# A change to a kernel

A Trainium2 kernel in raw Bass. Each change is traced through the code before it is run; then its result is given, and at the end why.

## The inputs

From the reference program:

~~~python
kernel_name = 'mk_xattn_ffn_d4_seqx_r8_d6fe4b'
~~~

The reference program's inputs, by name, type and shape:

~~~text
x: float32 [16, 56, 128]
ctx_1024: float32 [16, 1500, 128]
mask_BxS2_bk0: bool [16, 1500]
L0_xattn_Wq: float32 [128, 128]
L0_ffn_Wg: float32 [128, 8]
L0_ffn_bg: float32 [8]
L0_ffn_W1: float32 [8, 128, 512]
L0_ffn_b1: float32 [8, 512]
L0_ffn_W2: float32 [8, 512, 128]
L0_ffn_b2: float32 [8, 128]
L1_xattn_Wq1: float32 [128, 128]
L1_xattn_Wk1: float32 [128, 128]
L1_xattn_Wv1: float32 [128, 128]
L1_xattn_Wq2: float32 [128, 128]
L1_xattn_Wk2: float32 [128, 128]
L1_xattn_Wv2: float32 [128, 128]
L1_xattn_fc1_w: float32 [128, 128]
L1_xattn_fc1_b: float32 [128]
L1_xattn_fc2_w: float32 [128, 128]
L1_xattn_fc2_b: float32 [128]
L1_xattn_ln1_g: float32 [128]
L1_xattn_ln1_b: float32 [128]
L1_xattn_ln2_g: float32 [128]
L1_xattn_ln2_b: float32 [128]
L1_xattn_ln3_g: float32 [128]
L1_xattn_ln3_b: float32 [128]
L1_ffn_w_gate: float32 [384, 128]
L1_ffn_w_up: float32 [384, 128]
L1_ffn_w_down: float32 [128, 384]
L2_xattn_Wq: float32 [128, 1024]
L2_xattn_bq: float32 [1024]
L2_xattn_Wv: float32 [128, 1024]
L2_xattn_bv: float32 [1024]
L2_xattn_Wfc: float32 [1152, 128]
L2_xattn_bfc: float32 [128]
L2_xattn_gamma: float32 [128]
L2_xattn_beta: float32 [128]
L2_ffn_Win: float32 [128, 64]
L2_ffn_bin_: float32 [64]
L2_ffn_W1: float32 [64, 16]
L2_ffn_b1: float32 [64, 16]
L2_ffn_W2: float32 [64, 16]
L2_ffn_b2: float32 [64]
L2_ffn_Wout: float32 [64, 128]
L2_ffn_bout: float32 [128]
L3_xattn_W_Q: float32 [128, 128]
L3_xattn_b_Q: float32 [128]
L3_xattn_W_K: float32 [128, 128]
L3_xattn_b_K: float32 [128]
L3_xattn_W_V: float32 [128, 128]
L3_xattn_b_V: float32 [128]
L3_xattn_W_O: float32 [128, 128]
L3_xattn_b_O: float32 [128]
L3_ffn_router_w: float32 [128, 8]
L3_ffn_w1: float32 [8, 128, 512]
L3_ffn_b1: float32 [8, 512]
L3_ffn_w2: float32 [8, 512, 128]
L3_ffn_b2: float32 [8, 128]
L3_ffn_gamma: float32 [8, 128]
L3_ffn_beta: float32 [8, 128]
~~~

## The kernel

This version passes the check below. Parts that the changes do not touch are left out, as marked.

~~~python
from contextlib import ExitStack
import numpy as np
import concourse.bass as bass
from concourse import mybir
F32 = mybir.dt.float32
F32R = mybir.dt.float32r
I32 = mybir.dt.int32
U8 = mybir.dt.uint8
ALU = mybir.AluOpType
ACT = mybir.ActivationFunctionType
X_AXIS = mybir.AxisListType.X
XY_AXES = mybir.AxisListType.XY
BATCH, TOK, D = 16, 56, 128
PAIRS = BATCH // 2
HALF = 64
KEYS = 1500
CHUNK = 125
CHUNKS = KEYS // CHUNK
BANKS = 3
BANK_KEYS = KEYS // BANKS
HEADS = 16
# ... lines 22 to 30 left out
M2, INNER = 64, 16
NEG = -3.0e38
HALF_TOK = BATCH // 2 * TOK
SETS = 4
# ... lines 35 to 41 stand in the diff
        self.eng, self.sem, self.n, self.base = eng, sem, 0, 0
    def __call__(self, ins):
        self.n += 1
        ins.then_inc(self.sem, 1)
# ... lines 46 to 48 left out
def wait_for(eng, sem, count):
    if not (isinstance(count, int) and count == 0):
        eng.wait_ge(sem, count)
# ... lines 52 to 66 left out
def live(known, lag, total):
    return known is None or lag <= known < total + lag
class Stack:
# ... lines 70 to 72 left out
    def sem(self, ctx, name):
        sem = ctx.enter_context(self.nc.semaphore(f"{self.stage}_{name}"))
# ... lines 75 to 90 left out
    def sb(self, ctx, name, shape, dt=F32):
        return ctx.enter_context(self.nc.sbuf_tensor(f"{self.stage}_{name}", shape, dt))
# ... lines 93 to 101 left out
        chain(v.scalar_tensor_tensor(out=out, in0=tt, scalar=1.5, in1=out, op0=ALU.add, op1=ALU.mult))
def layer_norm(v, chain, dst, src, w, eps, ready=None):
    stats, mv, rstd, work = w
    for t in range(PAIRS):
        last = v.bn_stats(stats[:, t, :], src[:, t, :])
# ... lines 107 to 111 left out
    for t in range(PAIRS):
        last = v.tensor_scalar(dst[:, t, :], src[:, t, :], mv[:, t, 0:1], rstd[:, t:t + 1],
# ... lines 114 to 120 left out
class Kernel(Stack):
# ... lines 122 to 172 left out
    def local_attention(self, stage, self_keys, load_ahead=None):
        nc, t = self.nc, self.t
        self.stage = stage
        X, XN, ident, blockm, PS = self.X, self.XN, self.ident, self.blockm, self.PS
        scale = 1.0 / np.sqrt(8.0) if self_keys else 1.0 / np.sqrt(float(D))
        with ExitStack() as ctx:
# ... lines 179 to 182 left out
            S = self.sb(ctx, "S", [128, PAIRS, 128])
# ... lines 184 to 219 left out
            def _(pe):
# ... lines 221 to 223 left out
                for k in range(2):
# ... lines 225 to 227 left out
                    mm.then_inc(xt_ps, 1)
# ... lines 229 to 252 left out
                for k in range(2):
# ... lines 254 to 257 left out
                    mm.then_inc(o_ps, 1)
# ... lines 259 to 265 left out
            def _(act):
                act.wait_ge(fold_ps, 1)
                act.copy(fold[:, :], PS[:, 7, 0:128]).then_inc(fold_in, 1)
                for k in range(2):
                    act.wait_ge(xt_ps, k + 1)
                    act.copy(flat(XT)[:, 512 * k:512 * k + 512], PS[:, k, :]).then_inc(xt_in, 1)
# ... lines 272 to 276 left out
                for k in range(2):
                    act.wait_ge(pt_ps, k + 1)
                    act.copy(flat(PT)[:, 512 * k:512 * k + 512], PS[:, k, :]).then_inc(pt_in, 1)
                for k in range(2):
                    act.wait_ge(o_ps, k + 1)
                    act.copy(flat(OT)[:, 512 * k:512 * k + 512], PS[:, 2 + k, :]).then_inc(o_in, 1)
            @block.vector
            def _(v):
# ... lines 285 to 312 left out
                v.tensor_tensor(S[:, :, :], S[:, :, :], red[:, 0, :].unsqueeze(2).to_broadcast([128, PAIRS, 128]),
                                ALU.subtract).then_inc(s_ready, 1)
# ... lines 315 to 332 left out
    def moe(self, stage, final):
        nc, t = self.nc, self.t
        self.stage = stage
        X, XN, ident, PS = self.X, self.XN, self.ident, self.PS
        W1, W2 = (t["L3_ffn_w1"], t["L3_ffn_w2"]) if final else (t["L0_ffn_W1"], t["L0_ffn_W2"])
        B1 = t["b1T3"] if final else t["b1T0"]
        with ExitStack() as ctx:
# ... lines 340 to 397 left out
            def _(pe):
                pe.wait_ge(w_in, 16 * SETUP_DMAS)
                for k in range(2):
# ... lines 401 to 403 left out
                    mm.then_inc(xt_ps, 1)
# ... lines 405 to 459 left out
            def _(act):
                for k in range(2):
                    act.wait_ge(xt_ps, k + 1)
                    act.copy(flat(XT)[:, 512 * k:512 * k + 512], PS[:, k, :]).then_inc(xt_in, 1)
                for k in range(2):
                    act.copy(flat(XTh)[:, 512 * k:512 * k + 512], PS[:, k, :]).then_inc(xth_in, 1)
# ... lines 466 to 580 left out
    def gates(self, v, chain, logits, lg, red, G, l_ready, p_ready, final, bias):
        shape = [128, PAIRS, EXPERTS]
        wide = lambda r: r.unsqueeze(2).to_broadcast(shape)
        L, cand, best, L2, P, less = (lg[:, k, :, :] for k in range(6))
# ... lines 585 to 590 left out
        for k, (src, hit) in enumerate(((L, best), (L2, cand))):
# ... lines 592 to 651 left out
    def cross_attention(self, w, col, row, gb, cT, c, w_in, cT_in, c_in, load_features, load_keys,
# ... lines 653 to 655 left out
        X, XN, ident, PS = self.X, self.XN, self.ident, self.PS
        scale = 1.0 / float(np.sqrt(8.0))
        with ExitStack() as ctx:
# ... lines 659 to 663 left out
            P = [self.sb(ctx, f"P{s}", [128, KEYS]) for s in range(2)]
# ... lines 665 to 676 left out
            inv_in, kidx_in = self.sem(ctx, "inv_in"), self.sem(ctx, "kidx_in")
# ... lines 678 to 878 left out
    def quantised_ffn(self, WQ):
        nc, t = self.nc, self.t
        self.stage = "l1q"
        X, XN, ident, PS = self.X, self.XN, self.ident, self.PS
# ... lines 883 to 994 left out
    def unit_ffn(self):
        nc, t = self.nc, self.t
        self.stage = "l2f"
        X, XN, ident, PS = self.X, self.XN, self.ident, self.PS
# ... lines 999 to 1010 left out
            S = self.sb(ctx, "S", [128, PAIRS * 128])
# ... lines 1012 to 1089 left out
    def head_attention(self, stage, J, weights, padded):
# ... lines 1091 to 1093 left out
        with ExitStack() as whole:
            QP = self.sb(whole, "QP", [128, BATCH * ROWS])
# ... lines 1096 to 1100 left out
            heads = lambda g: QP[:, :].rearrange("p (b h q) -> p b h q", b=BATCH, h=HEADS)[
# ... lines 1102 to 1104 left out
            def load_context(sp, b):
                one = bass.ds(b, 1)
                sp.dma_start(cT[:, :], t["ctxT"][one].rearrange("a d k -> d (a k)")).then_inc(raw_in, 16)
                sp.dma_start(c[:, :].rearrange("k (c d) -> k c d", d=D), t["ctx_1024"][one].rearrange(
                    "a (c k) d -> k (a c) d", k=CHUNK)).then_inc(raw_in, 16)
# ... lines 1110 to 1118 left out
    def fold_heads(self, stage, J, scale, QP, CH, cout, wx, XT, heads, tokens, weights,
# ... lines 1120 to 1122 left out
        X, XN, ident, PS = self.X, self.XN, self.ident, self.PS
        query_out = weights.get("query_out")
        with ExitStack() as ctx:
# ... lines 1126 to 1135 left out
            (w_in, b_ps, b_in, wide_in, c_in, xn_ready, xt_ps, xt_in, q_ps, q_in, step, ql_ps) = (
                self.sem(ctx, n) for n in ("w_in", "b_ps", "b_in", "wide_in", "c_in", "xn_ready", "xt_ps",
# ... lines 1138 to 1143 left out
            def _(sp):
# ... lines 1145 to 1150 left out
                for k, name in enumerate(("wk", "woT", "bq", "bv")):
                    src = weights[name] if k < 2 else weights[name].partition_broadcast(128)
                    sp.dma_start(wide[:, k, :], src).then_inc(wide_in, 16)
                load_context(sp, 0)
            @block.tensor
            def _(pe):
# ... lines 1157 to 1165 left out
                for k in range(2):
# ... lines 1167 to 1169 left out
                    mm.then_inc(xt_ps, 1)
# ... lines 1171 to 1182 left out
            def queries(eng, n):
                dst = heads(n % 2)[:, :, n // 2, :]
                src = PS[:, 4 + n % 4, 0:HALF_TOK].rearrange("p (b q) -> p b q", q=TOK)
                return dst, src
            @block.scalar
            def _(act):
                for g in range(8):
# ... lines 1190 to 1192 left out
                    act.copy(dst, PS[:, g, :]).then_inc(b_in, 1)
                for k in range(2):
                    act.wait_ge(xt_ps, k + 1)
                    if query_out is not None:
                        act.copy(flat(XT)[:, 512 * k:512 * k + 512], PS[:, 2 + k, :])
                    act.copy(flat(XTh)[:, 512 * k:512 * k + 512], PS[:, 2 + k, :]).then_inc(xt_in, 1)
                act.wait_ge(c_in, 1)
                for n in range(0, 2 * HEADS, 2):
                    act.wait_ge(q_ps, n + 1)
                    dst, src = queries(act, n)
# ... lines 1203 to 1205 left out
            def _(v):
# ... lines 1207 to 1217 left out
                for g in range(4):
                    v.wait_ge(b_in, g + 1)
                    v.tensor_tensor(BHl[:, 512 * g:512 * g + 512], PS[:, g, :],
                                    BHh[:, 512 * g:512 * g + 512], ALU.subtract).then_inc(bl_in, 1)
                for k in range(2):
                    v.wait_ge(xt_in, k + 1)
                    v.tensor_tensor(flat(XTl)[:, 512 * k:512 * k + 512], PS[:, 2 + k, :],
                                    flat(XTh)[:, 512 * k:512 * k + 512], ALU.subtract).then_inc(xtl_in, 1)
                for n in range(1, 2 * HEADS, 2):
                    v.wait_ge(q_ps, n + 1)
                    dst, src = queries(v, n)
                    v.tensor_scalar(dst, src, scale, cq[:, n // 2:n // 2 + 1], ALU.mult, ALU.add
                                    ).then_inc(ql_ps, 1)
    def attend(self, stage, QP, QH, QL, padded, cT, c, raw_in, load_context):
        nc, t = self.nc, self.t
        self.stage = stage + "att"
        ident, PS = self.ident, self.PS
        with ExitStack() as ctx:
            cTh, cTl = (self.sb(ctx, n, [128, 2, KEYS], F32R) for n in ("cTh", "cTl"))
            cc = self.sb(ctx, "cc", [CHUNK, 2, CHUNKS, 2, D], F32R)
            P = [self.sb(ctx, f"P{s}", [128, KEYS]) for s in range(2)]
# ... lines 1239 to 1245 left out
            (high_in, split, split_step, q_in, e_ps, top_in, p_in, pn_in, pt_ps, hi_in, lo_in,
             o_ps, pair_in, single_in, inv_in, mask_in) = (self.sem(ctx, n) for n in (
# ... lines 1248 to 1254 left out
            LAG, BT = 4, BATCH_TILES
            UNROLL = 2 * BT
# ... lines 1257 to 1267 left out
            def bank(j):
# ... lines 1269 to 1285 left out
            def _(g):
                chain = Chain(g, split_step)
                def low_part(slot, k):
                    half = slice(k % 2 * (KEYS // 2), (k % 2 + 1) * (KEYS // 2))
                    some = slice(k % 2 * (CHUNKS // 2), (k % 2 + 1) * (CHUNKS // 2))
# ... lines 1291 to 1297 left out
                def split_query(n, m):
# ... lines 1299 to 1303 left out
                    g.tensor_tensor(QL[m % 2][:, :], QP[:, at], QH[m % 2][:, :], ALU.subtract).then_inc(q_in, 1)
# ... lines 1305 to 1321 left out
            def _(pe):
                def one(n, u, known):
# ... lines 1324 to 1346 left out
                    if live(known, back, TILES):
# ... lines 1348 to 1379 left out
                        if chunks[-1] == CHUNKS - 1:
                            mm.then_inc(o_ps, size)
                run_steps(pe, TILES, LAG, UNROLL, one)
            @block.scalar
            def _(act):
                def high_part(slot, k):
                    if k == 0:
                        act.copy(cTh[:, slot, :], cT[:, :]).then_inc(high_in, 1)
                    else:
                        act.copy(cc[:, slot, :, 0, :], c[:, :].rearrange("k (c d) -> k c d", d=D)
                                 ).then_inc(high_in, 1)
                def mask_part(slot):
                    act.activation(maskb[:, :], mask8[slot][:, :], ACT.Copy, scale=NEG).then_inc(mask_in, 1)
                def one(n, u, known):
                    s, s1 = u % 2, (u + 1) % 2
                    if live(known, 1, TILES):
                        u1 = (u - 1) % UNROLL
                        if known is None or known - 1 - place_free(u1) >= 0:
                            act.wait_ge(o_ps, n - place_free(u1))
# ... lines 1399 to 1403 left out
                    if live(known, 0, TILES):
                        act.wait_ge(top_in, n + 1)
                        if known is None or known >= 2:
                            act.wait_ge(pt_ps, 3 * n - 3)
                            act.wait_ge(inv_in, n - 1)
                        Pv = P[s][:, :].rearrange("p (b k) -> p b k", b=BANKS)
                        act.activation(Pv, Pv if padded else PS[:, 3 * s:3 * s + 3, 0:BANK_KEYS], ACT.Exp,
                                       bias=neg[:, s:s + 1], accum_out=total[:, s:s + 1]).then_inc(p_in, 1)
                    back, size, chunks = piece(u)
                    if size == 2 and chunks[0] > 0 and live(known, back, TILES):
                        a = (u - back) % UNROLL
                        act.wait_ge(o_ps, n - back + 2)
# ... lines 1416 to 1418 left out
                        else:
                            for j in range(2):
                                act.copy(QP[:, bass.ds((n - back + j) * 128, 128)],
                                         PS[:, bank(a), 128 - 128 * j:256 - 128 * j]).then_inc(pair_in, 1)
                    if padded and u % BT == BT - 1 and (known is None or known < TILES - BT):
                        act.wait_ge(mask_raw[1 - u // BT], n // UNROLL * 16 + 16 + 16 * (u // BT))
                        settle(act, self.passed)
                        mask_part(1 - u // BT)
                    if u % BT in (1, 3) and (known is None or known < TILES - BT):
                        b = n // BT
                        act.wait_ge(raw_in, 32 * b + 64)
                        if known is None or known >= BT:
                            act.wait_ge(e_ps if u % BT == 1 else o_ps, BT * b)
# ... lines 1432 to 1440 left out
            def _(v):
                def one(n, u, known):
                    s, s1 = u % 2, (u + 1) % 2
                    if live(known, 0, TILES):
                        v.wait_ge(e_ps, n + 1)
                        E = PS[:, 3 * s:3 * s + 3, 0:BANK_KEYS]
                        if padded:
# ... lines 1448 to 1456 left out
                            v.tensor_scalar(neg[:, s:s + 1], top[:, s:s + 1], -1.0, None,
                                            ALU.mult).then_inc(top_in, 1)
                        else:
                            v.tensor_reduce(neg[:, s:s + 1], E, XY_AXES, ALU.max, negate=True
                                            ).then_inc(top_in, 1)
# ... lines 1462 to 1469 left out
                    if live(known, 0, TILES):
                        v.wait_ge(p_in, n + 1)
                        v.reciprocal(inv[:, s:s + 1], total[:, s:s + 1]).then_inc(inv_in, 1)
                        v.wait_ge(inv_in, n + 1)
# ... lines 1474 to 1476 left out
                    if size == 1 and live(known, back, TILES):
                        v.wait_ge(o_ps, n - back + 1)
                        low = PS[:, bank((u - back) % UNROLL), 128:256]
                        v.tensor_copy(O[:, :], low).then_inc(o_low, 1)
                        v.wait_ge(o_low, (n - back + 1) // BT)
                        v.tensor_tensor(QP[:, bass.ds((n - back) * 128, 128)],
                                        PS[:, bank((u - back) % UNROLL), 0:128], O[:, :], ALU.add
                                        ).then_inc(single_in, 1)
                v.wait_ge(high_in, 1)
                v.tensor_tensor(cTl[:, 0, :], cT[:, :], cTh[:, 0, :], ALU.subtract).then_inc(split, 2)
                v.wait_ge(high_in, 2)
                v.tensor_tensor(cc[:, 0, :, 1, :], c[:, :].rearrange("k (c d) -> k c d", d=D),
                                cc[:, 0, :, 0, :], ALU.subtract).then_inc(split, 2)
                run_steps(v, TILES, LAG, UNROLL, one)
    def combine(self, stage, QP, CH, cout, wx, XT, heads, tokens, weights):
        nc, t = self.nc, self.t
        self.stage = stage + "comb"
        X, XN, ident, PS = self.X, self.XN, self.ident, self.PS
        query_out, norm = weights.get("query_out"), weights.get("norm")
        with ExitStack() as ctx:
# ... lines 1497 to 1509 left out
            def _(pe):
                for g in range(2):
# ... lines 1512 to 1514 left out
                    for h in range(HEADS):
                        mm = pe.matmul(z, CH[:, h, :], heads(g)[:, :, h, :],
# ... lines 1517 to 1534 left out
            def _(v):
# ... lines 1536 to 1539 left out
                if norm:
                    chain(v.tensor_copy(Z[:, :, :], zp))
                    layer_norm(v, chain, XN, Z, ln, 1e-5)
                    v.wait_ge(gb_in, 32)
                    self.affine(v, chain, XN, gb)
                    chain(v.tensor_tensor(X[:, :, :], X[:, :, :], XN[:, :, :], ALU.add))
                else:
                    chain(v.tensor_tensor(X[:, :, :], zp, X[:, :, :], ALU.add))
    def small_head_attention(self):
        t = self.t
        self.stage = "l3"
# ... lines 1551 to 1557 stand in the diff
    def attend_sets(self, OC, cout, WOS, wos_in):
        nc, t = self.nc, self.t
        self.stage = "l3att"
        X, XN, ident, PS = self.X, self.XN, self.ident, self.PS
        scale = 1.0 / float(np.sqrt(8.0))
        GROUPS = BATCH * SETS
        LAG, UNROLL = 5, 2 * SETS
        HROWS = SET_ROWS // 2
        ROWS17 = SETS * VCOLS
        with ExitStack() as ctx:
            QM = self.sb(ctx, "QM", [96 + BATCH, SETS * BATCH * TOK], F32R)
            Q3 = QM[0:96, :].rearrange("p (g b q) -> p g b q", g=SETS, b=BATCH)
            maskb = QM[96:96 + BATCH, 0:KEYS]
            QB = [self.sb(ctx, f"QB{s}", [99, SETS, SET_ROWS], F32R) for s in range(2)]
# ... lines 1572 to 1578 stand in the diff
            OB = self.sb(ctx, "OB", [SETS * VCOLS, SETS, SET_ROWS])
            BM = self.sb(ctx, "BM", [96, SETS])
            negm = self.sb(ctx, "negm", [HROWS, 2, 2])
            negs = self.sb(ctx, "negs", [HROWS, 2, 2, 3], F32R)
# ... lines 1583 to 1591 left out
            some = self.sb(early, "some", [BATCH, 2])
            somew = self.sb(early, "somew", [BATCH, 128])
            fcol = self.sb(early, "fcol", [128, BATCH])
# ... lines 1595 to 1610 stand in the diff
            ct_in = [self.sem(ctx, f"ct_in{s}") for s in range(2)]
            oc_in = self.sem(ctx, "oc_in")
            block = ctx.enter_context(nc.Block())
# ... lines 1614 to 1618 left out
            def _(sp):
# ... lines 1620 to 1633 left out
                one_row = lambda p, m: self.ones[0:p, 0:CHUNK].unsqueeze(1).to_broadcast([p, m, CHUNK])
                for s in range(2):
                    sp.dma_start(KS[s][97:99, :, :].bitcast(F32).rearrange("p g (c k) -> p (g c) k", k=CHUNK),
                                 one_row(2, SETS * CHUNKS)).then_inc(ones_in, 16)
# ... lines 1638 to 1640 left out
                def remap(b):
# ... lines 1642 to 1649 left out
                    for g in range(SETS):
                        for r, src, done in ((0, kh, kh_in), (1, kh, kh_in), (2, kl, kl_in)):
                            sp.wait_ge(done, BANKS * b + BANKS)
                            sp.dma_start(KS[s][32 * r:32 * r + 32, g, :].bitcast(F32),
                                         src[32 * g:32 * g + 32, :].bitcast(F32)).then_inc(ks_in[s][g], 16)
                def extract(b):
                    sp.wait_ge(o_in, SETS * (b + 1))
                    for h in range(SETS):
                        rows = slice(VCOLS * h, VCOLS * h + VCOLS)
                        sp.dma_start(OC[rows, b, :, :], OB[rows, :, TOK * h:TOK * h + TOK]
                                     ).then_inc(oc_in, 16)
# ... lines 1661 to 1667 stand in the diff
                                sp.dma_start(WOS[at:at + 8, :, :], t["L3_xattn_W_O"].rearrange(
                                    "(g h j) d -> h j g d", g=SETS, h=SETS)[h]).then_inc(wos_in, 16)
                    else:
                        extract(b - 1)
                    if b + 2 < BATCH:
                        sp.wait_ge(v_ps, BANKS * (b + 1))
# ... lines 1674 to 1679 left out
            def project_keys(pe, s, i, bank):
                pe.matmul(PS[:, bank, 0:BANK_KEYS], wk[:, :], cT[s][:, BANK_KEYS * i:BANK_KEYS * i + BANK_KEYS],
                          start=True, stop=True).then_inc(k_ps, 1)
            def project_values(pe, s, i, bank):
                for j in range(4):
                    at = CHUNK * (4 * i + j)
                    mm = pe.matmul(PS[0:CHUNK, bank, 128 * j:128 * j + 128], cT[s][:, at:at + CHUNK], wv[:, :],
                                   start=True, stop=True)
                mm.then_inc(v_ps, 1)
            @block.tensor
            def _(pe):
                pe.wait_ge(w_in, 48)
                pe.wait_ge(ct_in[0], 16)
                for i in range(BANKS):
                    project_keys(pe, 0, i, i)
                for i in range(BANKS):
                    project_values(pe, 0, i, 3 + i)
                for k in range(2):
                    pe.wait_ge(xn_ready, k + 1)
                    for j in range(4):
                        mm = pe.transpose(PS[:, 6 + k, 128 * j:128 * j + 128], XN[:, 4 * k + j, :], ident[:, :])
                    mm.then_inc(xt_ps, 1)
                pe.wait_ge(q_w_in, 16 * (3 + 3 * SETS + 3))
                pe.wait_ge(kl_in, 1)
# ... lines 1704 to 1712 left out
                def one(n, u, known):
                    b = n // SETS
                    def rows(half):
                        s, g = u // SETS, u % SETS
                        if half == 0:
                            pe.wait_ge(ks_in[s][g], n // UNROLL * 48 + 48)
                        if half == 0 and g == 0:
                            pe.wait_ge(mask_in[s], n // UNROLL * 16 + 16)
                            if known == 0:
                                pe.wait_ge(ones_in, 64)
                        if half == 0:
                            pe.wait_ge(qb_in, n + 1)
                        if known is None or known + half > 0:
                            pe.wait_ge(top_in, 2 * n + half)
                        for i in range(BANKS):
                            if i == 2 and half == 0:
                                if g > 0 and live(known, 1, GROUPS - SETS):
                                    pe.wait_ge(kl_in, b * BANKS + BANKS + g)
                                if g == 0 and live(known, 8, GROUPS):
                                    pe.wait_ge(inv_in, (n - SETS) // SETS)
# ... lines 1733 to 1736 left out
                        mm.then_inc(sr_ps, 1)
                    def turned(part):
                        s, g = (u - 1) % UNROLL // SETS, (u - 1) % SETS
                        if part == 0:
                            pe.wait_ge(m_in, n)
                            thirds = (n - 1) // SETS * BANKS + (BANKS, None, BANKS + 1, BANKS + 2)[g] if g != 1 else 0
                        if known is None or known - 1 + part > 0:
                            pe.wait_ge(p_in, 2 * n - 2 + part)
# ... lines 1745 to 1751 stand in the diff
                        mm.then_inc(st_ps, 1)
                    def maxima():
                        if known is None or known >= 3:
                            pe.wait_ge(o_in, n - 2)
                        pe.wait_ge(negs_in, n)
# ... lines 1757 to 1759 left out
                        mm.then_inc(t_ps, 1)
                    def values(chunks):
                        s, g = (u - 2) % UNROLL // SETS, (u - 2) % SETS
                        if chunks[0] == 0:
                            pe.wait_ge(m_in, n - 1)
                            if known is None or known >= 4:
                                pe.wait_ge(o_in, n - 3)
                            pe.wait_ge(vl_in, (n - 2) // SETS * BANKS + BANKS)
                        parts = 1 if chunks[0] < PART else 2
                        pe.wait_ge(pl_in, 2 * n - 4 + parts)
                        if parts == 1:
                            pe.wait_ge(p_in, 2 * n - 2)
# ... lines 1772 to 1781 stand in the diff
                                               start=first, stop=last)
                        if last:
                            mm.then_inc(o_ps, 1)
                    if live(known, 2, GROUPS):
                        values((0, 1, 2, 3))
                    if live(known, 1, GROUPS):
                        maxima()
                    if live(known, 0, GROUPS):
                        rows(0)
                    if live(known, 1, GROUPS):
                        turned(0)
                    if live(known, 2, GROUPS):
                        values((4, 5, 11))
                    if live(known, 0, GROUPS):
                        rows(1)
                    if live(known, 1, GROUPS):
                        turned(1)
                    if live(known, 2, GROUPS):
                        values((6, 7, 8, 9, 10))
                    g, more = u % SETS, known is None or known < GROUPS - SETS
                    if g < BANKS and more:
                        if g == 0:
                            pe.wait_ge(ct_in[1 - u // SETS], (b + 1) // 2 * 16 + 16)
                        pe.wait_ge(top_in, 2 * n + 2)
                        project_keys(pe, 1 - u // SETS, g, 2)
                    if g == 3 and live(known, 7, GROUPS):
                        if known is None or known < GROUPS:
                            pe.wait_ge(top_in, 2 * n + 2)
                        pe.wait_ge(oc_in, n // SETS * (16 * SETS))
                        pe.matmul(PS[0:ROWS17, 2, 0:SET_ROWS], SEL[:, :, :].rearrange("p h c -> p (h c)"),
                                  OC[:, bass.ds((n - SETS) // SETS, 1), :, :].rearrange("p b g q -> p (b g q)"),
                                  start=True, stop=True).then_inc(den_ps, 1)
                    if g >= 2 and more:
                        pe.wait_ge(p_in, 2 * n)
                        project_values(pe, 1 - u // SETS, g - 2, 5)
                    if g == 0 and (known is None or SETS <= known < GROUPS):
                        pe.wait_ge(p_in, 2 * n)
                        project_values(pe, u // SETS, 2, 5)
                run_steps(pe, GROUPS, LAG, UNROLL, one, peeled=1)
            def high_keys(act, b, i, bank):
                act.wait_ge(k_ps, b * BANKS + i + 1)
                act.activation(kh[:, BANK_KEYS * i:BANK_KEYS * i + BANK_KEYS], PS[:, bank, 0:BANK_KEYS],
                               ACT.Identity, bias=bk[:, 0:1]).then_inc(kh_in, 1)
            heads = lambda s, i: VS[s][:, 4 * i:4 * i + 4, :, :].rearrange(
                "p k g (h c) -> p (k g h) c", c=VCOLS)
            def values_out(act, b, s, i, bank):
# ... lines 1828 to 1835 stand in the diff
                act.copy(maskf[:, :], mask8[:, :]).then_inc(maskf_in, 1)
                act.wait_ge(w_in, 48)
                for i in range(BANKS):
                    high_keys(act, 0, i, i)
                act.wait_ge(cleared, 1)
                values_out(act, 0, 0, 0, 3)
                for k in range(2):
                    act.wait_ge(xt_ps, k + 1)
                    act.copy(flat(XT)[:, 512 * k:512 * k + 512], PS[:, 6 + k, :]).then_inc(xt_in, 1)
                for i in range(1, BANKS):
                    values_out(act, 0, 0, i, 3 + i)
                for n in range(2 * SETS):
                    act.wait_ge(t2_in, n + 1)
                    act.copy(queries(n), wide(t2[n % 2][:, :])).then_inc(qh_in, 1)
                def one(n, u, known):
                    b = n // SETS
                    s = (u - 1) % 2
                    def powers(part):
                        act.wait_ge(st_ps, 2 * n - 1 + part)
                        if part == 0 and (known is None or known >= 3):
                            act.wait_ge(o_ps, n - 2)
# ... lines 1857 to 1865 stand in the diff
                        if a % SETS == 0 and (known is None or known - 2 >= SETS):
                            act.wait_ge(oc_in, (n - 2) // SETS * (16 * SETS))
                        act.copy(OB[:, a % SETS, :], PS[0:SETS * VCOLS, 6 + u % 2, 0:SET_ROWS]
# ... lines 1869 to 1876 stand in the diff
                    if g < BANKS and more:
                        if g == 0:
                            for x in range(SETS):
                                act.wait_ge(ks_in[u // SETS][x], n // UNROLL * 48 + 48)
# ... lines 1881 to 1883 left out
                    if g == 0 and (known is None or SETS <= known < GROUPS):
                        values_out(act, b, u // SETS, 2, 5)
                run_steps(act, GROUPS, LAG, UNROLL, one, peeled=1)
            @block.gpsimd
            def _(g):
                chain = Chain(g, self.sem(ctx, "built"))
                ones = lambda s: VS[s][:, :, :, :].rearrange("p k g (h c) -> p (k g h) c", c=VCOLS)[
                    :, :, VCOLS - 1:VCOLS].bitcast(F32)
# ... lines 1892 to 1898 stand in the diff
                    rows = BM[32 * r:32 * r + 32, :]
                    chain(g.affine_select(out=rows, in_=rows, compare_op=ALU.is_ge, fill=0.0, base=0,
                                          pattern=[[-8, SETS]], channel_multiplier=1))
                    chain(g.affine_select(out=rows, in_=rows, compare_op=ALU.is_ge, fill=0.0, base=7,
                                          pattern=[[8, SETS]], channel_multiplier=-1))
# ... lines 1904 to 1913 stand in the diff
                                    ).then_inc(q3_in, 1)
                def block_queries(b, s, x):
                    g.tensor_tensor(
# ... lines 1917 to 1938 stand in the diff
                        block_queries(b + 1, 1 - u // SETS, x)
                    if live(known, 1, GROUPS):
# ... lines 1941 to 1948 stand in the diff
                chain = Chain(v, step)
                def low_keys(b, i, bank):
                    at = slice(BANK_KEYS * i, BANK_KEYS * i + BANK_KEYS)
# ... lines 1952 to 1957 stand in the diff
                chain(v.tensor_scalar(some[:, 1:2], some[:, 0:1], -1.0, 1.0, ALU.mult, ALU.add))
                v.tensor_copy(somew[:, :], some[:, 1:2].to_broadcast([BATCH, 128])).then_inc(some_in, 1)
                v.tensor_scalar(maskb[:, :], maskf[:, :], some[:, 1:2], HIDDEN, ALU.mult, ALU.mult
                                ).then_inc(maskb_in, 1)
                for i in range(BANKS):
# ... lines 1963 to 1967 left out
                def scaled(n):
# ... lines 1969 to 1971 left out
                    v.scalar_tensor_tensor(
                        out=wide(t2[n % 2][:, :]), in0=wide(PS[0:96, 6 + n % 2, 0:HALF_TOK]),
                        scalar=bq3[:, n // 2:n // 2 + 1],
                        in1=fcol[0:96, 8 * (n % 2):8 * (n % 2) + 8].unsqueeze(2).to_broadcast([96, 8, TOK]),
# ... lines 1976 to 1981 stand in the diff
                    if g > 0 and live(known, 1, GROUPS - SETS):
                        low_keys(b + 1, g - 1, 2)
                    if g == 0 and live(known, 8, GROUPS):
                        v.wait_ge(den_ps, (n - SETS) // SETS)
                        v.reciprocal(inv[:, :, :].rearrange("p g q -> p (g q)"), PS[0:ROWS17, 2, 0:SET_ROWS]
                                     ).then_inc(inv_in, 1)
                    if live(known, 1, GROUPS):
                        a = (u - 1) % UNROLL
# ... lines 1990 to 1995 stand in the diff
                                        ALU.max, negate=True).then_inc(top_in, 1)
                    if g == 0 and live(known, 8, GROUPS):
                        v.wait_ge(inv_in, (n - SETS) // SETS)
                        settle(v, self.passed)
                        on = OC[:, bass.ds((n - UNROLL) // SETS, 1), :, :].rearrange("p b g q -> p (b g) q")
                        v.tensor_tensor(on, on, inv[:, :, :], ALU.mult).then_inc(on_in, 1)
                    if live(known, 0, GROUPS):
                        v.wait_ge(sr_ps, 2 * n + 2)
                        v.tensor_reduce(negm[:, u % 2, 1:2], PS[0:HROWS, 0:3, 0:BANK_KEYS], XY_AXES,
                                        ALU.max, negate=True).then_inc(top_in, 1)
                        v.wait_ge(top_in, 2 * n + 2)
                        if known is None or known >= 2:
                            v.wait_ge(t_ps, n - 1)
                        v.tensor_copy(negs[:, u % 2, :, 1], negm[:, u % 2, :]).then_inc(nh_in, 1)
# ... lines 2010 to 2021 stand in the diff
        nc = self.nc
        self.stage = "l3comb"
        X, ident, PS = self.X, self.ident, self.PS
        with ExitStack() as ctx:
# ... lines 2026 to 2033 left out
            def _(pe):
                for h in range(2):
                    for g in range(SETS):
                        mm = pe.matmul(PS[:, 4 + h, 0:HALF_TOK], WOS[:, g, :], OC[:, 8 * h:8 * h + 8, g, :],
# ... lines 2038 to 2074 left out
def xattn_ffn_layers(nc, t, out):
    k = Kernel(nc, t, out)
    with ExitStack() as ctx:
        k.stage = "all"
        k.passed = k.sem(ctx, "passed")
        k.X, k.XN = k.sb(ctx, "X", [128, PAIRS, D]), k.sb(ctx, "XN", [128, PAIRS, D])
# ... lines 2081 to 2084 left out
        k.PS = ctx.enter_context(nc.psum_tensor("PS", [128, 8, 512], F32))
# ... lines 2086 to 2132 left out
~~~

## The check

Each version is built for the chip and then run in the instruction-level simulator with its race detector on. The run must end, and the outputs must be finite and agree with the reference within bounds. A version can fail by a data race, a semaphore race, a deadlock, NaN or inf, wrong values, a read of memory that it has not written, or a refusal by the build. The simulator fills memory that was never written with NaN and refuses most reads of bytes that still belong to an earlier tile.

## Change 1, to the kernel above

~~~diff
--- before.py
+++ after.py
@@ -35,7 +35,7 @@
 SET_ROWS = HEADS // SETS * TOK
 VCOLS = 17
 PART = CHUNKS // 2
-SPLIT = PART - 1
+HALVED = CHUNKS - 1
 HIDDEN = -2.0 ** 126
 class Chain:
     def __init__(self, eng, sem):
@@ -1551,7 +1551,7 @@
         with ExitStack() as whole:
             OC = self.sb(whole, "OC", [SETS * VCOLS, BATCH, SETS, TOK])
             cout = self.sb(whole, "cout", [128, 1])
-            WOS = self.sb(whole, "WOS", [SETS * VCOLS, SETS, D])
+            WOS = self.XN[0:SETS * VCOLS, 0:SETS, :]
             wos_in = self.sem(whole, "wos_in")
             self.attend_sets(OC, cout, WOS, wos_in)
             self.join_sets(OC, cout, WOS)
@@ -1572,7 +1572,6 @@
             KS = [self.sb(ctx, f"KS{s}", [99, SETS, KEYS], F32R) for s in range(2)]
             VS = [self.sb(ctx, f"VS{s}", [CHUNK, CHUNKS, SETS, SETS * VCOLS], F32R) for s in range(2)]
             cT = [self.sb(ctx, f"cT{s}", [128, KEYS]) for s in range(2)]
-            VF = self.sb(ctx, "VF", [CHUNK, 64, 8])
             SEL = self.sb(ctx, "SEL", [ROWS17, SETS, VCOLS])
             inv = self.sb(ctx, "inv", [ROWS17, SETS, TOK])
             kh, kl = (self.sb(ctx, n, [128, KEYS], F32R) for n in ("kh", "kl"))
@@ -1595,16 +1594,16 @@
             ln = self.norm_scratch(early)
             early.close()
             P = [self.sb(ctx, f"P{s}", [CHUNK, CHUNKS, SET_ROWS]) for s in range(2)]
-            PH, PL = ([self.sb(ctx, f"{n}{s}", [CHUNK, 2, SPLIT, SET_ROWS], F32R) for s in range(2)]
+            PH, PL = ([self.sb(ctx, f"{n}{s}", [CHUNK, HALVED, SET_ROWS], F32R) for s in range(2)]
                       for n in ("PH", "PL"))
             (w_in, q_w_in, mask_raw, ones_in, cleared, xn_ready, step, maskf_in, some_in, f_ps, fcol_in,
              xt_ps, xt_in, q_ps, t2_in, qh_in, q3_in, maskb_in) = (self.sem(ctx, n) for n in (
                  "w_in", "q_w_in", "mask_raw", "ones_in", "cleared", "xn_ready", "step", "maskf_in",
                  "some_in", "f_ps", "fcol_in", "xt_ps", "xt_in", "q_ps", "t2_in", "qh_in", "q3_in",
                  "maskb_in"))
-            (k_ps, kh_in, kl_in, v_ps, vh_in, vf_in, vl_in, den_ps, inv_in, on_in, qb_in, sr_ps, top_in, nh_in, negs_in, t_ps, m_in,
+            (k_ps, kh_in, kl_in, v_ps, vh_in, vl_in, wos_clear, den_ps, inv_in, on_in, qb_in, sr_ps, top_in, nh_in, negs_in, t_ps, m_in,
              st_ps, p_in, ph_in, pl_in, o_ps, o_in) = (self.sem(ctx, n) for n in (
-                 "k_ps", "kh_in", "kl_in", "v_ps", "vh_in", "vf_in", "vl_in", "den_ps", "inv_in", "on_in", "qb_in", "sr_ps", "top_in", "nh_in",
+                 "k_ps", "kh_in", "kl_in", "v_ps", "vh_in", "vl_in", "wos_clear", "den_ps", "inv_in", "on_in", "qb_in", "sr_ps", "top_in", "nh_in",
                  "negs_in", "t_ps", "m_in", "st_ps", "p_in", "ph_in", "pl_in", "o_ps", "o_in"))
             mask_in = [self.sem(ctx, f"mask_in{s}") for s in range(2)]
             ks_in = [[self.sem(ctx, f"ks_in{s}{g}") for g in range(SETS)] for s in range(2)]
@@ -1661,7 +1660,7 @@
                 remap(0)
                 for b in range(BATCH):
                     if b == 0:
-                        sp.wait_ge(cleared, 1)
+                        sp.wait_ge(wos_clear, 1)
                         for h in range(SETS):
                             for r in range(2):
                                 at = VCOLS * h + 8 * r
@@ -1745,7 +1744,7 @@
                         for k in range(PART):
                             if k == 4 and part == 0 and g != 1 and (
                                     known is None or known - 1 < GROUPS - (SETS if g else 0)):
-                                pe.wait_ge(vf_in, thirds)
+                                pe.wait_ge(vl_in, thirds)
                             at = CHUNK * (PART * part + k)
                             mm = pe.matmul(PS[0:CHUNK, 3 + k // 2, SET_ROWS * (k % 2):SET_ROWS * (k % 2) + SET_ROWS],
                                            KS[s][:, g, at:at + CHUNK], QB[s][:, g, :], start=True, stop=True)
@@ -1772,10 +1771,10 @@
                         out = PS[0:SETS * VCOLS, 6 + u % 2, 0:SET_ROWS]
                         for k in chunks:
                             first, last = k == 0, k == CHUNKS - 2
-                            if k % PART < SPLIT:
-                                pe.matmul(out, VS[s][:, k, g, :], PH[u % 2][:, k // PART, k % PART, :],
+                            if k < HALVED:
+                                pe.matmul(out, VS[s][:, k, g, :], PH[u % 2][:, k, :],
                                           start=first, stop=False)
-                                mm = pe.matmul(out, VS[s][:, k, g, :], PL[u % 2][:, k // PART, k % PART, :],
+                                mm = pe.matmul(out, VS[s][:, k, g, :], PL[u % 2][:, k, :],
                                                start=False, stop=last)
                             else:
                                 mm = pe.matmul(out, VS[s][:, k, g, :].bitcast(F32), P[u % 2][:, k, :],
@@ -1828,8 +1827,6 @@
                 src = PS[0:CHUNK, bank, :].rearrange("p (x j) -> p x j", j=8)
                 act.wait_ge(v_ps, b * BANKS + i + 1)
                 act.copy(heads(s, i)[:, :, 0:8], src).then_inc(vh_in, 1)
-                act.wait_ge(vl_in, b * BANKS + i)
-                act.copy(VF[:, :, :], src).then_inc(vf_in, 1)
             @block.scalar
             def _(act):
                 act.wait_ge(mask_raw, 16)
@@ -1857,9 +1854,10 @@
                         act.activation(
                             P[s][:, PART * part:PART * part + PART, :].rearrange("p (i j) r -> p i (j r)", j=2),
                             PS[0:CHUNK, 3:6, 0:2 * SET_ROWS], ACT.Exp).then_inc(p_in, 1)
-                    def high_part():
-                        act.wait_ge(p_in, 2 * n - 1)
-                        act.copy(PH[s][:, 0, :, :], P[s][:, 0:SPLIT, :]).then_inc(ph_in, 1)
+                    def high_part(part):
+                        some = slice(PART * part, min(PART * part + PART, HALVED))
+                        act.wait_ge(p_in, 2 * n - 1 + part)
+                        act.copy(PH[s][:, some, :], P[s][:, some, :]).then_inc(ph_in, 1)
                     def outputs():
                         a = (u - 2) % UNROLL
                         act.wait_ge(o_ps, n - 1)
@@ -1869,8 +1867,9 @@
                                  ).then_inc(o_in, 1)
                     if live(known, 1, GROUPS):
                         powers(0)
-                        high_part()
+                        high_part(0)
                         powers(1)
+                        high_part(1)
                     if live(known, 2, GROUPS):
                         outputs()
                     g, more = u % SETS, known is None or known < GROUPS - SETS
@@ -1892,7 +1891,6 @@
                 chain(g.memset(ones(0), 1.0))
                 chain(g.memset(ones(1), 1.0))
                 chain(g.memset(negs[:, :, :, :].bitcast(F32), 1.0))
-                chain(g.memset(WOS[:, :, :], 0.0))
                 chain(g.memset(SEL[:, :, :], 0.0))
                 chain(g.memset(BM[:, :], 1.0))
                 for r in range(3):
@@ -1904,10 +1902,6 @@
                 chain(g.affine_select(out=SEL[:, :, :], in_=SEL[:, :, :], compare_op=ALU.not_equal, fill=1.0,
                                       base=1 - VCOLS, pattern=[[-VCOLS, SETS], [0, VCOLS]], channel_multiplier=1))
                 g.sem_inc(cleared, 1)
-                def low_values(b, s, i):
-                    g.wait_ge(vf_in, b * BANKS + i + 1)
-                    g.tensor_tensor(heads(s, i)[:, :, 8:16], VF[:, :, :], heads(s, i)[:, :, 0:8], ALU.subtract
-                                    ).then_inc(vl_in, 1)
                 def low_queries(n):
                     g.wait_ge(qh_in, n + 1)
                     g.tensor_tensor(queries(n)[32:64], wide(t2[n % 2][32:64, :]), queries(n)[32:64], ALU.subtract
@@ -1917,22 +1911,15 @@
                         QB[s][0:96, x, :].rearrange("p (h q) -> p h q", q=TOK),
                         Q3[0:96, x, bass.ds(b, 1), :].to_broadcast([96, SETS, TOK]),
                         BM[:, :].unsqueeze(2).to_broadcast([96, SETS, TOK]), ALU.mult).then_inc(qb_in, 1)
-                for i in range(BANKS):
-                    low_values(0, 0, i)
-                g.wait_ge(vl_in, BANKS)
                 for n in range(2 * SETS):
                     low_queries(n)
                 g.wait_ge(q3_in, 2 * SETS)
                 for x in range(SETS):
                     block_queries(0, 0, x)
+                g.wait_ge(xt_ps, 2)
+                g.memset(WOS, 0.0).then_inc(wos_clear, 1)
                 def one(n, u, known):
                     b, x = n // SETS, u % SETS
-                    if x == 3 and live(known, 1, GROUPS - SETS):
-                        low_values(b + 1, 1 - u // SETS, 0)
-                    if x == 0 and live(known, 1, GROUPS - SETS):
-                        low_values(b, u // SETS, 1)
-                    if x == 1 and (known is None or SETS < known < GROUPS):
-                        low_values(b, u // SETS, 2)
                     if known is None or known < GROUPS - SETS:
                         g.wait_ge(sr_ps, 2 * n)
                         settle(g, self.passed)
@@ -1941,8 +1928,9 @@
                         s = (u - 1) % 2
                         for part in range(2):
                             g.wait_ge(ph_in, 2 * n - 1 + part)
-                            g.tensor_tensor(PL[s][:, part, :, :], P[s][:, PART * part:PART * part + SPLIT, :],
-                                            PH[s][:, part, :, :], ALU.subtract).then_inc(pl_in, 1)
+                            some = slice(PART * part, min(PART * part + PART, HALVED))
+                            g.tensor_tensor(PL[s][:, some, :], P[s][:, some, :], PH[s][:, some, :],
+                                            ALU.subtract).then_inc(pl_in, 1)
                 run_steps(g, GROUPS, LAG, UNROLL, one, peeled=1)
             @block.vector
             def _(v):
@@ -1952,6 +1940,10 @@
                     v.wait_ge(kh_in, b * BANKS + i + 1)
                     v.scalar_tensor_tensor(out=kl[:, at], in0=PS[:, bank, 0:BANK_KEYS], scalar=bk[:, 0:1],
                                            in1=kh[:, at], op0=ALU.add, op1=ALU.subtract).then_inc(kl_in, 1)
+                def low_values(b, s, i, bank):
+                    v.wait_ge(vh_in, b * BANKS + i + 1)
+                    v.tensor_tensor(heads(s, i)[:, :, 8:16], PS[0:CHUNK, bank, :].rearrange("p (x j) -> p x j", j=8),
+                                    heads(s, i)[:, :, 0:8], ALU.subtract).then_inc(vl_in, 1)
                 layer_norm(v, chain, XN, X, ln, 1e-5, xn_ready)
                 v.wait_ge(maskf_in, 1)
                 chain(v.tensor_reduce(some[:, 0:1], maskf[:, :], X_AXIS, ALU.min))
@@ -1976,6 +1968,8 @@
                         op0=ALU.add, op1=ALU.mult).then_inc(t2_in, 1)
                 for n in range(2 * SETS):
                     scaled(n)
+                    if n < BANKS:
+                        low_values(0, 0, n, 3 + n)
                 v.wait_ge(cleared, 1)
                 def one(n, u, known):
                     b, g = n // SETS, u % SETS
@@ -1990,6 +1984,12 @@
                         v.wait_ge(t_ps, n)
                         v.tensor_copy(QB[a // SETS][96:99, a % SETS, :],
                                       PS[0:3, 6 + a % 2, 256:256 + SET_ROWS]).then_inc(m_in, 1)
+                    if g == 3 and live(known, 1, GROUPS - SETS):
+                        low_values(b + 1, 1 - u // SETS, 0, 5)
+                    if g == 0 and live(known, 1, GROUPS - SETS):
+                        low_values(b, u // SETS, 1, 5)
+                    if g == 1 and (known is None or SETS < known < GROUPS):
+                        low_values(b, u // SETS, 2, 5)
                     if live(known, 0, GROUPS):
                         v.wait_ge(sr_ps, 2 * n + 1)
                         v.tensor_reduce(negm[:, u % 2, 0:1], PS[0:HROWS, 0:3, 0:BANK_KEYS], XY_AXES,
@@ -2010,12 +2010,6 @@
                         v.wait_ge(nh_in, n + 1)
                         v.tensor_tensor(negs[:, u % 2, :, 2], negm[:, u % 2, :], negs[:, u % 2, :, 1],
                                         ALU.subtract).then_inc(negs_in, 1)
-                    if live(known, 1, GROUPS):
-                        s = (u - 1) % 2
-                        v.wait_ge(p_in, 2 * n)
-                        if known is None or known >= 3:
-                            v.wait_ge(o_ps, n - 2)
-                        v.tensor_copy(PH[s][:, 1, :, :], P[s][:, PART:PART + SPLIT, :]).then_inc(ph_in, 1)
                 run_steps(v, GROUPS, LAG, UNROLL, one, peeled=1)
                 v.wait_ge(on_in, BATCH)
     def join_sets(self, OC, cout, WOS):
~~~

### Trace

1. Hunks in order.
 - `SPLIT` becomes `HALVED` = 11.
 - `WOS` becomes a view of `XN[0:68, 0:4, :]`.
 - `VF` goes.
 - `PH`/`PL` go from `[125, 2, 5, 224]` to `[125, 11, 224]`.
 - `vf_in` goes and `wos_clear` comes.
 - SP waits on `wos_clear` instead of `cleared`.
 - PE `turned` waits on `vl_in` for bank 5.
 - `values` splits chunks 0 to 10.
 - ACT drops the `VF` copy and gains `high_part(1)`.
 - gpsimd loses `low_values` and clears `WOS` late.
 - The vector engine gains `low_values` reading PSUM, and loses its `PH` copy.

2. Space. Each of the four `PH`/`PL` tensors grows by 224·4 = 896 B per partition, 3584 in all. `VF` frees 64·8·4 = 2048 and `WOS` frees 4·128·4 = 2048. The net is 512 B less. The semaphore count is unchanged.

3. Does the `XN` alias overwrite live data? The vector engine writes `XN` in `layer_norm`, PE waits for `xn_ready` k+1 and transposes it, and the last transpose of each half increments `xt_ps`. gpsimd runs `g.wait_ge(xt_ps, 2)` before `g.memset(WOS, 0.0)`. Both halves have then been read, because matmuls complete in program order. No later printed use of `XN` in this stage appears, and `join_sets` unpacks only `X, ident, PS`. The view has `WOS`'s old shape and F32 type, and slicing a view is already done with `maskb[:, :]`. The memset covers all 68 rows before SP's `wos_clear` wait, so rows 17h+16 read as zero.

4. Can SP now hang on `wos_clear`? gpsimd reaches it after `low_queries` (`qh_in`), `q3_in` 8, four `block_queries` and `xt_ps`. `qh_in` needs ACT, vector and PE prologue work. The SP loads these use, such as `q_w_in`, appear to be issued before the loop, though some of those lines are left out. `remap(0)` waits on `kh_in` and `kl_in` of batch 0, produced in the prologue. No printed edge leads from gpsimd back to the `WOS` loads. The old `cleared` wait is implied, since gpsimd passes it earlier.

5. Prologue values. Vector runs `scaled(n)` then `low_values(0, 0, n, 3 + n)` for n = 0, 1, 2, waiting on `vh_in` 1, 2, 3. ACT issues `values_out` for i = 0, then the `XT` copies, then i = 1, 2, all before its loop on `t2_in`. It no longer waits on `vl_in`, so no cycle arises. Vector writes `VS[0]` before its own `v.wait_ge(cleared, 1)`, which looks exposed. However, `vh_in` is raised only after ACT's `act.wait_ge(cleared, 1)`, so the memset is ordered first.

6. Operands of `low_values`: one PSUM input `[125, 64, 8]` (64·8 = 512 floats, one bank), one SBUF input and an SBUF output of 4·4·4 = 64 by 8, all starting at partition 0. The Trainium skill allows VectorE one PSUM tensor input, and there is exactly one. The F32R output is of the kind `kl` already has from vector.

7. Does PE overwrite banks 3 to 5 while vector still reads them? The first `turned` is at n = 1: k = 0..3 write banks 3 and 4 after `pe.wait_ge(m_in, 1)`. That is raised in vector's step 1, behind the prologue reads on a strict FIFO queue, and that step itself waits on `t_ps`. k = 4 writes bank 5 after `vl_in` ≥ 3. Middle trips:
 - `project_values` at u%4 = 2 fills bank 5 with third 0 of b+1. The next step's `turned` has g = 2 and waits for 3b+4, which is that third's `vl_in`.
 - At u%4 = 3, third 1: the next wait is 3(b−1)+5 = 3b+2 with b the new batch.
 - At u%4 = 0, third 2: the next is 3b+3.

 All three match. A bank conflict with ACT's copy is closed by `v.wait_ge(vh_in, b * BANKS + i + 1)`, and ACT's next read of bank 5 by `st_ps`, which follows `vl_in`.

8. Could PE's stricter wait deadlock? At step n with g = 3, vector first does `low_keys` (ACT step n−1), then waits on `t_ps` n. PE's `maxima` raises that before `turned(0)`. Then `low_values` waits on `vh_in`, produced by ACT at the end of step n−1 from PE's step n−1 projection. Only after that does vector wait on `sr_ps` 2n+1. So `vl_in` needs nothing from PE later than `maxima` in step n. The g = 0 and g = 1 placements have the same shape. ACT's step n−1 end needs `o_ps` n−2 and `k_ps`, both from PE's step n−1.

9. Last trips. g = 3 with `live(known, 1, 60)` covers n = 3..59, so batches 1..15. g = 0 covers 4..60, and g = 1 with 4 < n < 64 covers 5..61. That gives 15 thirds each, plus 3 in the prologue: `vl_in` ends at 48. `values` at n−2 = 63 waits for 15·3+3 = 48. PE's wait for n−1 = 58 is 46, batch 15's first third.

10. Split of `P`. `high_part(0)` takes 0:6 after `p_in` 2n−1, `high_part(1)` takes 6:11 after `p_in` 2n. `ph_in` now has one producer and still makes two increments per group, matching gpsimd's 2n−1+part. `values((4, 5, 11))` has parts = 1: chunk 5 is now in part 0, and chunk 11 is read plain under the `p_in` 2n−2 wait. k = 0 starts and k = 10 stops, issued last.

11. Vector's removed block carried waits `p_in` 2n and `o_ps` n−2. The `o_ps` wait guarded reuse of `PH[s]` part 1. ACT now writes that, behind `powers(0)`'s `act.wait_ge(o_ps, n - 2)`: group n−3, the slot's previous user, is finished. `PL` follows through `ph_in`. Do other vector writes need those waits? `negs` has `t_ps` n−1, and the `QB` rows have `t_ps` n, after PE's earlier `turned`. None is left open.

12. `VS` reuse: at step 4b+2 ACT overwrites the buffer of batch b−1, after `outputs` waited on `o_ps` 4b+1, so group 4b−1 is done. Vector's low columns follow `vh_in`. `P`, `PH` and `PL` may sit on closed early scratch, but their first writes follow `st_ps`, hence `m_in` (vector past its prologue) and `qb_in` (gpsimd past `low_queries`).

13. Weighing: no fault was found. The riskiest new access is vector's direct read of bank 5 while PE is about to refill it, closed by `pe.wait_ge(vl_in, thirds)`. The `XN` alias is closed by `g.wait_ge(xt_ps, 2)`. Left-out lines keep some doubt, and the forecast is that the version passes.

Verdict before the run: it passes the check (chance of passing: 86 in 100).

### Result

The version failed with a data race.

~~~text
RaceCondition: Single-core race (core 0)
WRITE(l3att_inv) without proper synchronization with prior op READ(l3att_inv) which is DVE instruction #1855, but this WRITE is only synchronized with DVE instructions through #1854.
Prior Instruction I-10537 : DVE TensorTensor out=[dt.float32@l3_OC_set+3136:[[3584, 68], [1, 224]]] in=[dt.float32@l3_OC_set+3136:[[3584, 68], [1, 224]], dt.float32@l3att_inv_set:[[224, 68], [1, 224]]] op=AluOpType.mult  update:S[l3att_on_in]++1
Current Instruction I-10539 : DVE Reciprocal wait:S[l3att_den_ps]>=16 out=[dt.float32@l3att_inv_set:[[224, 68], [1, 224]]] in=[dt.float32@PS_set+1024:[[4096, 68], [1, 224]]]  update:S[l3att_inv_in]++1
~~~

## Trying a fix

The READ is the vector engine's `OC` multiply at n = 64: its offset 3136 is 14·224, batch 14. The WRITE is the next `v.reciprocal`, at n = 68, where `den_ps` >= 16 holds. Up to n = 60 the second `negm` reduction follows the multiply, and vector waits for its `top_in`. At n = 64 it is gone. Before the change, the removed `PH` copy followed there: its `ph_in` led through `pl_in`, `o_ps`, `o_in`, `oc_in` to `den_ps`. Now the last counted vector work, the `m_in` copy, precedes the multiply, so nothing proves #1855 finished. The repair must supply its completion before `inv` is rewritten. The multiply already raises `on_in`, 15 times for n = 8 to 64; waiting for it before the last reciprocal keeps ACT's `high_part(1)`. Earlier rewrites keep their `top_in` order.

~~~diff
--- before.py
+++ after.py
@@ -1977,4 +1977,6 @@
                         low_keys(b + 1, g - 1, 2)
                     if g == 0 and live(known, 8, GROUPS):
+                        if known is not None and known > GROUPS:
+                            v.wait_ge(on_in, (n - UNROLL) // SETS)
                         v.wait_ge(den_ps, (n - SETS) // SETS)
                         v.reciprocal(inv[:, :, :].rearrange("p g q -> p (g q)"), PS[0:ROWS17, 2, 0:SET_ROWS]
~~~

At n = 68 the wait is for (68 − 8)/4 = 15, exactly the multiplies already issued, so it cannot deadlock; the sixteenth increment comes after it on the same engine. No space or semaphore is added. PE's rewrite of bank 2 at n = 67 is ordered behind the reciprocal of n = 64 by `m_in` 64. What remains is a fault hidden in `join_sets` or later, perhaps around the `XN` alias, or wrong values; both look unlikely. Chance of passing: 88 in 100.

The patched version passed the check.

The pass confirms the added order; the patched version was not run on a chip. The patch cures the fault: the last rewrite of `inv` now waits for the 15 multiplies already issued. It keeps the whole change. No other printed place shows the same slip.

## Why change 1 failed

The rule, from the message, is that queue order on the vector engine does not count as completion. Before the change, a counted vector increment behind the multiply protected these lines; the change moved that increment to ACT. Chip harm is unsettled: the Trainium skill measures stale same-engine read-after-write, not this write-after-read. The `den_ps` wait still follows a long chain from the `m_in` copy just before the multiply, through group 63's output and its DMAs. That makes harm unlikely but does not order the multiply (not run).

The trace in hindsight. Step 11 failed. It listed the waits of the removed block and asked "Do other vector writes need those waits?", answering with `negs` and `QB`: "None is left open." `inv` was never tested. The step also treated the block only as a holder of waits and a guard of `PH` reuse. Its `.then_inc(ph_in, 1)` was itself an edge: the last vector increment of a step.

Step 9 ran the last trips but only for `vl_in`. Running the vector queue there from `live(known, 8, GROUPS)` would have shown n = 64 ending in the multiply and n = 68 opening with the reciprocal, with no printed `on_in` wait between them.

The counts in steps 2, 7, 9 and 10 hold on recount.

To carry over. When an instruction moves off an engine, list the earlier instructions on that queue that its semaphore increment proved complete, and run the pipeline's last trips, where the other increments have already stopped.
